# A change to a kernel

A Trainium2 kernel in raw Bass. Each change is traced through the code before it is run; then its result is given, and at the end why.

## The inputs

The reference program's inputs, by name, type and shape:

~~~text
x: float32 [8, 128, 128]
ctx_768: float32 [8, 128, 96]
L0_attn_W_in: float32 [128, 684]
L0_attn_W_out: float32 [256, 128]
L0_attn_dt_bias: float32 [4]
L0_attn_D_param: float32 [4]
L0_attn_Bn_g: float32 [64]
L0_attn_Bn_b: float32 [64]
L0_attn_Cn_g: float32 [64]
L0_attn_Cn_b: float32 [64]
L0_xattn_w_q: float32 [128, 1024]
L0_xattn_w_kv: float32 [96, 2048]
L0_xattn_w_out: float32 [1024, 128]
L0_xattn_b_out: float32 [128]
L0_ffn_w1: float32 [8, 512, 128]
L0_ffn_w2: float32 [8, 128, 256]
L0_ffn_router_w: float32 [8, 128]
L1_attn_W_qkv: float32 [384, 128]
L1_attn_b_qkv: float32 [384]
L1_attn_W_out: float32 [128, 128]
L1_attn_b_out: float32 [128]
L1_xattn_Wq: float32 [128, 1024]
L1_xattn_Wk: float32 [96, 1024]
L1_xattn_Wv: float32 [96, 1024]
L1_xattn_Wo: float32 [1024, 128]
L1_xattn_bo: float32 [128]
L1_xattn_q_down: float32 [128, 32]
L1_xattn_q_up: float32 [32, 1024]
L1_xattn_q_alpha: float32 [1]
L1_xattn_k_down: float32 [96, 32]
L1_xattn_k_up: float32 [32, 1024]
L1_xattn_k_alpha: float32 [1]
L1_xattn_v_down: float32 [96, 32]
L1_xattn_v_up: float32 [32, 1024]
L1_xattn_v_alpha: float32 [1]
L1_xattn_o_down: float32 [1024, 32]
L1_xattn_o_up: float32 [32, 128]
L1_xattn_o_alpha: float32 [1]
L1_xattn_Wk_ipa: float32 [96, 1024]
L1_xattn_Wv_ipa: float32 [96, 1024]
L1_ffn_w_router: float32 [128, 8]
L1_ffn_w_gating: float32 [128, 8]
L1_ffn_w_gate: float32 [8, 128, 512]
L1_ffn_w_up: float32 [8, 128, 512]
L1_ffn_w_down: float32 [8, 512, 128]
~~~

## The kernel

This version passes the check below. Parts that the changes do not touch are left out, as marked.

~~~python
from contextlib import ExitStack
import numpy as np
import concourse.bass as bass
from concourse import mybir
F32 = mybir.dt.float32
BF16 = mybir.dt.bfloat16
F32R = mybir.dt.float32r
ALU = mybir.AluOpType
ACT = mybir.ActivationFunctionType
AX = mybir.AxisListType.X
P = 128
NB = 8
D = 128
DC = 96
EPS = 1e-5
# ... lines 16 to 26 left out
DI = 256
SH = 4
NS = 64
NA = 32
class Order:
    def __init__(self, eng, sem, i=0, per=0):
        self.eng, self.sem, self.i, self.per, self.n = eng, sem, i, per, 0
    def mark(self, ins):
        ins.then_inc(self.sem, 1)
        self.n += 1
        return self.n
    def wait(self, n=None):
        self.eng.wait_ge(self.sem, self.i * self.per + (self.n if n is None else n))
    def after(self, ins):
        self.mark(ins)
        self.wait()
    def close(self):
        assert self.n == self.per, f"the body has {self.n} ordered steps"
def bc(ap, shape):
    return ap.to_broadcast(list(shape))
class Program:
    def __init__(self, nc, ctx, early_ctx, cross0_ctx, a, out):
        self.nc, self.ctx, self.a, self.out = nc, ctx, a, out
        sb, self.sb = self.sbuf, self.sbuf
        self.bank = [ctx.enter_context(nc.psum_tensor(f"bank{n}", [P, 512], F32)) for n in range(8)]
        self.x = sb("x", [P, NB + 1, D])
        self.ctx_t = sb("ctx_t", [DC, NB + 1, P])
        self.ident = sb("ident", [P, P])
        self.ident_bf = sb("ident_bf", [P, P], BF16)
        self.sel = sb("sel", [P, NH, P], BF16)
        self.live_sems = []
        self.neg_half = sb("neg_half", [P, NB])
        self.zero = sb("zero", [P, 1])
# ... lines 60 to 72 left out
        self.ssm = {"w_in": early("ss_w_in", [P, 2 * DI + 2 * NS + 3 * SH + NA]), "gb": early("ss_gb", [P, 2, 2, NS]),
                    "dtb": early("ss_dtb", [P, SH]), "dpar": early("ss_dpar", [P, SH]), "w_out": early("ss_w_out", [P, 2, D])}
# ... lines 75 to 77 left out
    def wait_loads(self, eng, group):
        eng.wait_ge(self.in_sem[group], self.in_count[group])
    def sbuf(self, name, shape, dt=F32, ctx=None, side="left"):
        return (ctx or self.ctx).enter_context(self.nc.sbuf_tensor("sb_" + name, shape, dt, side=side))
    def sems(self, prefix, names):
        got = [self.nc.alloc_semaphore(name=f"{prefix}_{n}") for n in names.split()]
        self.live_sems += got
        return got
# ... lines 86 to 93 left out
def load_first_weights(pg, sp, fold0):
    a, ssm = pg.a, pg.ssm
# ... lines 96 to 101 left out
def load_later_weights(pg, sp):
    a, sw = pg.a, pg.self_w
    pg.load(sp, "w_out", pg.ssm["w_out"][:, :, :], a["L0_attn_W_out"].rearrange("(t p) d -> p t d", p=P))
    for c in range(1, NCH):
        pg.load(sp, "sel", pg.sel[32 * c:32 * c + 32, :, :], pg.sel[0:32, :, :])
# ... lines 107 to 109 left out
    pg.load(sp, "self", sw["bo"][:, :], a["L1_attn_b_out"].partition_broadcast(P))
    bqk = a["L1_attn_b_qkv"][0:2 * D].rearrange("(k t c w) -> c w k t", k=2, t=NH // NCH, c=NCH)
    with pg.nc.allow_non_contiguous_dma("biases of the queries and keys, one per partition"):
        for c in range(NCH):
# ... lines 114 to 146 stand in the diff
                                        fill=1.0, base=-part * NH, pattern=[[-1, NH], [0, P]],
                                        channel_multiplier=1).then_inc(const_done, 1)
        @block.vector
        def _(dve):
            dve.wait_ge(iota_done, 1)
# ... lines 152 to 166 stand in the diff
                act.wait_ge(ctx_tr, 4 * h + 4)
# ... lines 168 to 197 stand in the diff
    def __init__(self, pg, ctx):
        self.pg = pg
        (self.c_high_done, self.c_low_done, self.ones_done, self.wvt_ready, self.wvt_copied, self.g_ready, self.g_high_done,
         self.g_low_done, self.vo_ready, self.vo_read, self.vo_read_dve) = pg.sems("fo", (
            "c_high c_low ones_done wv_transposed wv_t_copied g_ready g_high g_low vo_ready vo_copied vo_copied_late"))
        sb = lambda n, s, dt=F32: pg.sbuf(f"c0_{n}", s, dt, ctx=ctx, side="right")
# ... lines 204 to 207 left out
        self.g_ps, self.vo_ps = pg.bank[6:8], pg.bank[0:6]
    def batches(self, t, h):
        return t[:, 4 * h:4 * h + 4, :].rearrange("c b k -> c (b k)")
    def scalar_context(self, h):
        self.pg.nc.scalar.copy(self.batches(self.c_high, h), self.pg.bank[h][0:DC, :]).then_inc(self.c_high_done, 1)
    def vector_context(self, dve, h):
        dve.wait_ge(self.c_high_done, h + 1)
        self.pg.nc.vector.tensor_tensor(self.batches(self.c_low, h), self.pg.bank[h][0:DC, :], self.batches(self.c_high, h),
                                        ALU.subtract).then_inc(self.c_low_done, 1)
# ... lines 217 to 219 left out
    def tensor_transposes(self, pe):
        self.pg.wait_loads(pe, "fold0")
        for t in range(NT):
            mm = self.pg.nc.tensor.transpose(self.g_ps[t // 4][:, (t % 4) * P:(t % 4) * P + DC], self.wv[:, t * P:(t + 1) * P],
                                             self.pg.ident[0:DC, 0:DC])
            if t % 4 == 3:
                mm.then_inc(self.wvt_ready, 1)
    def scalar_transposes(self, act):
        for k in range(2):
            act.wait_ge(self.wvt_ready, k + 1)
            self.pg.nc.scalar.copy(self.wv_t[:, 4 * k:4 * k + 4, :],
                                   self.g_ps[k][:, :].rearrange("p (t c) -> p t c", t=4)[:, :, 0:DC]).then_inc(self.wvt_copied, 1)
    def tensor_products(self, pe, k):
        pe.wait_ge(self.wvt_copied, 2)
        if k:
            pe.wait_ge(self.g_low_done, 2)
        for t in range(4 * k, 4 * k + 4):
            for g in range(2):
                rows = slice(64 * g, 64 * g + 64)
                mm = self.pg.nc.tensor.matmul(self.g_ps[g][0:DC, (t % 4) * P:(t % 4 + 1) * P], self.wv_t[rows, t, :],
                                              self.wo[rows, t, :], start=True, stop=True)
                if t % 4 == 3:
                    mm.then_inc(self.g_ready, 1)
    def product_bank(self, n):
        return self.g_ps[n % 2][0:DC, :].rearrange("c (h d) -> c h d", d=D)
    def scalar_products(self, act, k):
        for n in (2 * k, 2 * k + 1):
            act.wait_ge(self.g_ready, n + 1)
            self.pg.nc.scalar.copy(self.g_high[:, heads_of(n), :], self.product_bank(n)).then_inc(self.g_high_done, 1)
    def vector_products(self, dve, k):
        for n in (2 * k, 2 * k + 1):
            dve.wait_ge(self.g_high_done, n + 1)
            self.pg.nc.vector.tensor_tensor(self.g_low[:, heads_of(n), :], self.product_bank(n), self.g_high[:, heads_of(n), :],
                                            ALU.subtract).then_inc(self.g_low_done, 1)
    def tensor_values(self, pe, k):
        b, heads = k // 4, slice(4 * (k % 4), 4 * (k % 4) + 4)
        if k >= len(self.vo_ps):
            pe.wait_ge(self.vo_read, k - len(self.vo_ps) + 1)
        for i, (cp, gp) in enumerate(((self.c_low, self.g_high), (self.c_high, self.g_low), (self.c_high, self.g_high))):
            mm = self.pg.nc.tensor.matmul(self.vo_ps[k % len(self.vo_ps)][:, :], cp[:, b, :],
                                          gp[:, heads, :].rearrange("c h d -> c (h d)"), start=(i == 0), stop=(i == 2))
        mm.then_inc(self.vo_ready, 1)
    def scalar_values(self, act, k):
        act.wait_ge(self.vo_ready, k + 1)
        self.pg.nc.scalar.copy(self.pg.vo0[:, k // 4, 4 * (k % 4):4 * (k % 4) + 4, 0:D],
                               self.vo_ps[k % len(self.vo_ps)][:, :].rearrange("p (h d) -> p h d", d=D)).then_inc(self.vo_read, 1)
    def vector_values(self, dve, k):
        dve.wait_ge(self.vo_ready, k + 1)
        self.pg.nc.vector.tensor_copy(self.pg.vo0[:, k // 4, 4 * (k % 4):4 * (k % 4) + 4, 0:D],
                                      self.vo_ps[k % len(self.vo_ps)][:, :].rearrange("p (h d) -> p h d", d=D)).then_inc(self.vo_read_dve, 1)
class FoldLowRank:
    NI = NB * IPA
    def __init__(self, pg, ctx):
        self.pg, self.w = pg, pg.cross_w[1]
        self.alpha_scaled, self.ready, self.read, self.zeroed = pg.sems("fl", "alpha_scaled ready read zeroed")
        sb = lambda n, s: pg.sbuf(f"fl_{n}", s, ctx=ctx)
# ... lines 276 to 290 left out
        pg, w, nc = self.pg, self.w, self.pg.nc
# ... lines 292 to 312 left out
        pg, w, nc, u = self.pg, self.w, self.pg.nc, f"{c}{h}"
# ... lines 314 to 348 left out
    def scalar_image(self, act):
        act.wait_ge(self.ready, self.count["image"])
        act.wait_ge(self.zeroed, 2)
# ... lines 352 to 357 left out
    def scalar_product(self, act, c, h):
# ... lines 359 to 361 left out
        self.pg.nc.scalar.copy(self.half(c, h), self.bank(u)[0:rows, :]).then_inc(self.read, 1)
    def scalar_wq_t(self, act, h):
        u = f"wq_t{h}"
        act.wait_ge(self.ready, self.count[u])
        self.pg.nc.scalar.copy(self.wq_t[:, 4 * h:4 * h + 4, :].rearrange("p t d -> p (t d)"), self.bank(u)[:, :]).then_inc(self.read, 1)
    def gpsimd_zeros(self, pool):
        for t in self.img2:
            self.pg.nc.gpsimd.memset(t[:, :, :, :], 0.0).then_inc(self.zeroed, 1)
# ... lines 370 to 396 left out
def alibi_chunk(pg, c, done):
    for r in range(HPC):
        slope = -float(np.float32(2.0 ** (-8.0 * (NCH * r + c) / NH)))
# ... lines 400 to 419 stand in the diff
        bst = sb("bst", [P, NB, 2, 6])
        bmv = sb("bmv", [P, NB, 2, 2])
        bve = sb("bve", [P, 2 * NB])
        brs = sb("brs", [P, 2 * NB])
        half2 = sb("half2", [P, 2 * NB])
# ... lines 425 to 435 stand in the diff
        turns = sb("turns", [P, 2, NB * NA])
        rem = sb("rem", [P, 2, NB * NA])
        trig = room[:, 3 * 512:4 * 512].rearrange("p (k b n) -> p k b n", k=2, b=NB)
        r0 = sb("r0", [P, NB, NA])
        r1 = sb("r1", [P, NB, NA])
        r2 = sb("r2", [P, NB, NA])
        r3 = sb("r3", [P, NB, NA])
# ... lines 443 to 448 stand in the diff
            pg.wait_loads(sp, "w_in")
            load_later_weights(pg, sp)
        @block.gpsimd
        def _(pool):
            nc.gpsimd.memset(half2[:, :], -0.5).then_inc(masks0, 1)
# ... lines 454 to 461 stand in the diff
                nc.gpsimd.affine_select(out=m[:, :], in_=m[:, :], compare_op=op, fill=fill, base=base,
                                        pattern=[[step, P]], channel_multiplier=mul).then_inc(masks_done, 1)
            fold0.gpsimd_ones()
            pool.wait_ge(bc_var_ready, 1)
# ... lines 466 to 556 stand in the diff
            o.wait()
            for b in range(NB):
                for k in range(2):
                    o.mark(V.bn_aggr(bmv[:, b, k, :], bst[:, b, k, :]))
            o.wait()
            V.tensor_scalar(bve[:, :], bmv[:, :, :, 1].rearrange("p b k -> p (b k)"), EPS, None,
                            ALU.add).then_inc(bc_var_ready, 1)
            dve.wait_ge(sp_ln, 1)
            o.after(V.scalar_tensor_tensor(pu[:, :, :, :].rearrange("p b k h -> p (b k h)"), u[:, :, :, :].rearrange("p b k h -> p (b k h)"),
                                           0.0, lu[:, :, :, :].rearrange("p b k h -> p (b k h)"), ALU.max, ALU.add))
            dt = pu[:, :, 0, :]
            o.mark(V.tensor_scalar(au[:, :, 1, :], pu[:, :, 1, :], -1.0, -1e-4, ALU.mult, ALU.min))
            o.after(V.tensor_reduce(dtm[:, :, 0], dt, AX, ALU.add))
# ... lines 570 to 582 stand in the diff
            o.wait()
            o.after(V.tensor_scalar(turns[:, :, :], turns[:, :, :], MAGIC, None, ALU.add))
            o.after(V.tensor_scalar(turns[:, :, :], turns[:, :, :], -MAGIC, None, ALU.add))
            for k in range(2):
                o.mark(V.scalar_tensor_tensor(rem[:, k, :], turns[:, k, :], -HI, ph, ALU.mult, ALU.add))
            o.wait()
            o.after(V.scalar_tensor_tensor(rem[:, :, :].rearrange("p k n -> p (k n)"), turns[:, :, :].rearrange("p k n -> p (k n)"),
                                           -(TP - HI), rem[:, :, :].rearrange("p k n -> p (k n)"), ALU.mult, ALU.add))
# ... lines 591 to 596 stand in the diff
            o.after(V.tensor_tensor(bn[:, :, :, :], bn[:, :, :, :],
                                    bc(brs[:, :].rearrange("p (b k) -> p b k", b=NB).unsqueeze(3), [P, NB, 2, NS]), ALU.mult))
# ... lines 599 to 604 stand in the diff
                ev = bn[:, :, k, 0:NS:2]
                od = bn[:, :, k, 1:NS:2]
                o.mark(V.tensor_tensor(r0[:, :, :], ev, cos, ALU.mult))
                o.mark(V.tensor_tensor(r1[:, :, :], od, sin, ALU.mult))
                o.mark(V.tensor_tensor(r2[:, :, :], ev, sin, ALU.mult))
                o.after(V.tensor_tensor(r3[:, :, :], od, cos, ALU.mult))
                o.mark(V.tensor_tensor(br[:, :, k, 0:NS:2], r0[:, :, :], r1[:, :, :], ALU.subtract))
# ... lines 612 to 624 stand in the diff
    w_out = pg.ssm["w_out"]
    with ExitStack() as ctx:
        low_rank_weights(pg, ctx)
        fold = FoldLowRank(pg, ctx)
        (bc_in, rl_in, bct_ready, bct_copied, cb_ready, lg_ready, cbm_done, e_done, g_done, xs_done, own_done, y_ready,
         summed, y_done, yt_ready, yt_copied, o_ready, x_done) = pg.sems("sm", (
            "bc_in rl_in bct_ready bct_copied cb_ready decay_sum_ready cb_masked decay_done mix_ready xs_done own_done y_ready "
            "summed y_done yt_ready yt_copied out_ready x_done"))
        two = lambda n, s: [pg.sbuf(f"sm_{n}{p}", s, ctx=ctx) for p in range(2)]
        bcs, bct = two("bcs", [P, 3 * NS]), two("bct", [NS, 2, P])
# ... lines 635 to 641 left out
        def _(sp):
# ... lines 643 to 645 left out
        def _(pool):
            for n in range(NB):
# ... lines 648 to 651 left out
                nc.gpsimd.tensor_copy(bcs[n % 2][:, 0:2 * NS], br[:, n].rearrange("p k n -> p (k n)")).then_inc(bc_in, 1)
                nc.gpsimd.tensor_copy(bcs[n % 2][:, 2 * NS:], br[:, n, 0, :]).then_inc(bc_in, 1)
        @block.tensor
        def _(pe):
            def transpose_bc(n, p):
                pe.wait_ge(bc_in, 2 * n + 2)
                for k in range(2):
                    nc.tensor.transpose(bc_ps[p][:, k * P:(k + 1) * P], bcs[p][:, k * NS:k * NS + P],
                                        pg.ident[:, :]).then_inc(bct_ready, 1)
            def sum_decays(n, p):
                pe.wait_ge(rl_in, SH * (n + 1))
# ... lines 663 to 701 left out
        def _(act):
            def copy_bct(n, p):
                act.wait_ge(bct_ready, 2 * n + 2)
                nc.scalar.copy(bct[p][:, :, :].rearrange("n k l -> n (k l)"), bc_ps[p][0:NS, 0:2 * P]).then_inc(bct_copied, 1)
            def exp(n, p):
                act.wait_ge(lg_ready, n + 1)
                nc.scalar.activation(e[p][:, :, :].rearrange("p h l -> p (h l)"), lg_ps[p][:, :], ACT.Exp).then_inc(e_done, 1)
            def triangle_decays(n, p):
                if n >= 2:
                    act.wait_ge(lg_ready, n - 1)
                for h in range(SH):
                    nc.scalar.mul(rl[p][:, h, :], upper[:, :], logd[:, n, h:h + 1]).then_inc(rl_in, 1)
# ... lines 714 to 720 left out
            def turn(j, p, ahead, nxt):
# ... lines 722 to 725 left out
                nc.scalar.copy(yt[p][:, :, :].rearrange("p t l -> p (t l)"), y_ps[p][:, DI:2 * DI]).then_inc(yt_copied, 1)
# ... lines 727 to 733 left out
        def _(dve):
            V = nc.vector
            def weigh_x(n, p):
                xn = zx[:, n, DI:2 * DI].rearrange("p (h n) -> p h n", h=SH)
                V.tensor_tensor(xs[p][:, :, :], xn, bc(past[:, n].unsqueeze(2), [P, SH, NS]), ALU.mult).then_inc(xs_done, 1)
                V.tensor_tensor(t1[p][:, :, :], xn, bc(now[:, n].unsqueeze(2), [P, SH, NS]), ALU.mult).then_inc(own_done, 1)
            def mask_bc(n, p):
                dve.wait_ge(cb_ready, n + 1)
                V.tensor_tensor(cbm[p][:, :], bc_ps[p][:, 256:384], strict[:, :], ALU.mult).then_inc(cbm_done, 1)
            def mix(n, p):
                dve.wait_ge(e_done, n + 1)
                dve.wait_ge(cbm_done, n + 1)
                V.tensor_tensor(g[p][:, :, :], e[p][:, :, :], bc(cbm[p][:, :].unsqueeze(1), [P, SH, P]), ALU.mult).then_inc(g_done, 1)
# ... lines 747 to 751 left out
            def turn(j, p, ahead, nxt):
# ... lines 753 to 755 left out
                V.tensor_tensor(t, y_ps[p][:, 0:DI], t, ALU.add).then_inc(summed, 1)
                dve.wait_ge(summed, j + 1)
                V.tensor_tensor(y[p][:, :], t, zx[:, j, 0:DI], ALU.mult).then_inc(y_done, 1)
# ... lines 759 to 769 left out
    sb = lambda n, s: pg.sbuf(f"c1_{n}", s)
    w = {n: sb(n, [P if n in "qo" else DC, INNER]) for n in "qkvo"}
    w["o"] = w["o"][:, :].rearrange("p (t d) -> p t d", t=NT)
    w["bias"] = sb("bias", [P, D])
# ... lines 774 to 796 left out
    w, sb = pg.cross_w[1], lambda n, s: pg.sbuf(n, s, ctx=ctx)
# ... lines 798 to 811 left out
def cross_attention(pg, layer, side, ffn):
# ... lines 813 to 815 left out
    with ExitStack() as ctx:
        (split_ready, var_ready, rstd_ready, norm_order, xn_ready, proj_ready, proj_read, wvt_ready, wvt_copied, g_ready,
         g_high_done, g_low_done, c_high_done, c_low_done, ones_done, s_ready, s_read, nm_ready, st_ready, exp_done, av_ready,
         rinv_done, o_done, img_out_added, half_done, sum_order, x_done, last_sum) = pg.sems(f"ca{layer}", (
# ... lines 820 to 822 left out
        if layer:
            (img_ready, img_max, img_order, img_shifted, img_exp, p2_ready) = pg.sems("ca1_image", (
                "scores_ready max_done order shifted exp_done p_ready"))
        sb = lambda n, s, dt=F32: pg.sbuf(f"ca{layer}_{n}", s, dt, ctx=ctx, side=side)
        some = lambda k, n, s, dt=F32: [sb(f"{n}{p}", s, dt) for p in range(k)]
        st, mv, ve, rs = sb("st", [P, NB, 6]), sb("mv", [P, NB, 2]), sb("ve", [P, NB]), sb("rs", [P, NB])
        xn, xt = some(2, "xn", [P, D]), some(2, "xt", [P, P])
# ... lines 830 to 875 left out
        before = {u: max([count[v] for v in uses[:i] if bank_of(v) == bank_of(u)], default=0) for i, u in enumerate(uses)}
        block = ctx.enter_context(nc.Block())
        @block.sync
        def _(sp):
# ... lines 880 to 886 left out
        def _(pool):
# ... lines 888 to 928 left out
                nc.gpsimd.tensor_tensor(total[:, 0, :], total[:, 0, :], w["bias"][:, :], ALU.add).then_inc(sum_order, 1)
# ... lines 930 to 938 left out
                    nc.gpsimd.tensor_tensor(pg.x[:, LAST, :], pg.x[:, LAST, :], w["bias"][:, :], ALU.add).then_inc(last_sum, 1)
# ... lines 940 to 951 left out
        def _(pe):
# ... lines 953 to 1145 left out
        def _(act):
# ... lines 1147 to 1237 left out
        def _(dve):
# ... lines 1239 to 1379 left out
        self.pg, self.w = pg, pg.cross_w[1]
# ... lines 1381 to 1389 left out
    def tensor_values(self, pe):
        pe.wait_ge(self.qk_copied, 1)
        for t in range(NT):
            mm = self.pg.nc.tensor.matmul(self.ps[:, t * 64:(t + 1) * 64], self.w["o"][:, t, :],
                                          self.w["img2"][0][:, t, :, :].rearrange("p g n -> p (g n)"), start=True, stop=True)
        mm.then_inc(self.vw_ready, 1)
    def tensor_transposes(self, pe, half):
        pe.wait_ge(self.vw_copied, 1)
        if half:
            pe.wait_ge(self.vt_copied, 1)
        for b in range(4 * half, 4 * half + 4):
            mm = self.pg.nc.tensor.transpose(self.vt_ps[0:NH * IPA, (b % 4) * P:(b % 4 + 1) * P],
                                             self.vwb[:, b, :, :].rearrange("p h k -> p (h k)"), self.pg.ident[:, :])
        mm.then_inc(self.vt_ready, 1)
# ... lines 1404 to 1407 left out
    def scalar_values(self, act):
        act.wait_ge(self.vw_ready, 1)
        self.pg.nc.scalar.copy(self.vwb[:, :, :, :], self.ps[:, :].rearrange("p (h b k) -> p b h k", h=NH, b=NB)).then_inc(self.vw_copied, 1)
    def scalar_transposes(self, act, half):
        act.wait_ge(self.vt_ready, half + 1)
        self.pg.nc.scalar.copy(self.w["vw"][:, 4 * half:4 * half + 4, :].rearrange("n b d -> n (b d)"),
                               self.vt_ps[0:NH * IPA, :]).then_inc(self.vt_copied, 1)
def self_attention(pg):
# ... lines 1416 to 1420 left out
    with ExitStack() as ctx:
# ... lines 1422 to 1429 left out
        sb = lambda n, s, dt=F32: pg.sbuf(f"sa_{n}", s, dt, ctx=ctx, side="right")
# ... lines 1431 to 1434 left out
        st, mv, ve, rs = sb("st", [P, NB, 6]), sb("mv", [P, NB, 2]), sb("ve", [P, NB]), sb("rs", [P, NB])
        xn, xt = some(2, "xn", [P, D]), some(2, "xt", [P, P])
# ... lines 1437 to 1439 left out
        av_sb, rinv, on, ot = sb("av_sb", [P, NCH * P]), sb("rinv", [P, NH]), sb("on", [P, D]), sb("ot", [P, P])
# ... lines 1441 to 1451 left out
        def _(pool):
# ... lines 1453 to 1471 left out
        def _(pe):
# ... lines 1473 to 1620 left out
        def _(act):
# ... lines 1622 to 1678 left out
        def _(dve):
# ... lines 1680 to 1776 left out
class FeedForward:
    EARLY = NB - 2
    def __init__(self, pg, layer, ctx, side):
        self.pg, self.layer = pg, layer
# ... lines 1781 to 1793 left out
        sb = lambda n, s, dt=F32: pg.sbuf(f"ff{layer}_{n}", s, dt, ctx=ctx, side=side)
        two = lambda n, s, dt=F32: [sb(f"{n}{p}", s, dt) for p in range(2)]
        self.st, self.mv, self.ve, self.rs = sb("st", [P, NB, 6]), sb("mv", [P, NB, 2]), sb("ve", [P, NB]), sb("rs", [P, NB])
        self.xn, self.xt = two("xn", [P, D]), sb("xt", [P, NB, P])
# ... lines 1798 to 1805 left out
    def sync_load(self, sp, e):
        a, p = self.pg.a, e % 2
        w_in = (self.w_in_even, self.w_in_odd)[p]
# ... lines 1809 to 1828 left out
        V = self.pg.nc.vector
# ... lines 1830 to 1886 left out
        sb = lambda n, s, dt=F32: self.pg.sbuf(f"ff{layer}_{n}", s, dt, ctx=ctx, side=side)
        self.high, self.low = self.high + [sb("high1", [P, 2, F], F32R)], self.low + [sb("low1", [P, 2, F], F32R)]
        self.cw = sb("cw", [P, NE, NB])
        self.lg, self.mx, self.sm, self.pr = (sb("lg", [P, NB, K, NE]), sb("mx", [P, NB, K]), sb("sm", [P, NB, K]),
                                              sb("pr", [P, NB, K, NE]))
# ... lines 1892 to 1896 left out
        bank = self.pg.bank
# ... lines 1898 to 1901 left out
    def weights_low(self, eng, compute, n):
# ... lines 1903 to 1907 left out
        else:
            compute.tensor_tensor(self.low[p][:, :, :].rearrange("p g f -> p (g f)"), self.wt_ps[0][:, 0:2 * F],
                                  self.high[p][:, :, :].rearrange("p g f -> p (g f)"), ALU.subtract).then_inc(self.w_low, 1)
# ... lines 1911 to 1936 left out
    def tensor(self, pe, last_sum):
        pg, layer, nc, K, FT, EARLY, BK = self.pg, self.layer, self.pg.nc, self.K, self.FT, self.EARLY, self.BK
        PER, TB, F = 2 * FT, HALF // P, FT * P
        xt, xs, w_router, down, high, low, h = self.xt, self.xs, self.w_router, self.down, self.high, self.low, self.h
# ... lines 1941 to 1943 left out
        down_copied, lg_read, lg_ready, late_copied, xt_copied, low_ready = (
# ... lines 1945 to 1994 left out
        if not layer:
            pe.wait_ge(late_copied, 1)
            nc.tensor.transpose(self.router_ps, self.w_nat[:, :], pg.ident[0:NE, 0:NE]).then_inc(self.router_t_ready, 1)
# ... lines 1998 to 2021 left out
    def scalar(self, act):
        pg, layer, nc, K, FT, EARLY, BK = self.pg, self.layer, self.pg.nc, self.K, self.FT, self.EARLY, self.BK
# ... lines 2024 to 2029 left out
        def weights_high(e):
            p = e % 2
            if layer:
# ... lines 2033 to 2035 left out
                nc.scalar.copy(high[p][:, :, :], self.gate_up[p][:, :, :]).then_inc(w_high, 1)
            else:
# ... lines 2038 to 2040 left out
                nc.scalar.copy(high[p][:, :, :].rearrange("p g f -> p (g f)"), wt_ps[0][:, 0:2 * F]).then_inc(w_high, 1)
                act.wait_ge(wt_ready, 2 * e)
                nc.scalar.copy(down[p][:, :, :].rearrange("p t d -> p (t d)"), wt_ps[1][:, 0:F]).then_inc(down_copied, 1)
# ... lines 2044 to 2058 left out
        if not layer:
            act.wait_ge(self.router_t_ready, 1)
            nc.scalar.copy(self.w_router[:, :], self.router_ps).then_inc(self.router_t_copied, 1)
# ... lines 2062 to 2066 left out
        nc.scalar.activation(lg[:, :, :, :], lg[:, :, :, :], ACT.Exp).then_inc(e_done, 1)
# ... lines 2068 to 2072 left out
    def vector(self, dve):
        pg, layer, nc, K, FT, EARLY, BK = self.pg, self.layer, self.pg.nc, self.K, self.FT, self.EARLY, self.BK
        PER, TB, F = 2 * FT, HALF // P, FT * P
        s, h, cw, lg, mx, sm, pr, rank, gt, eq, lower = (self.s, self.h, self.cw, self.lg, self.mx, self.sm, self.pr, self.rank,
# ... lines 2077 to 2080 left out
        order_sem = self.order_sem
        o, V = Order(dve, order_sem), nc.vector
        cw_be = cw[:, :, :].rearrange("p e b -> p b e")
        def router_shift():
# ... lines 2085 to 2090 left out
            V.tensor_tensor(lg[:, :, :, :], lg[:, :, :, :], bc(mx[:, :, :].unsqueeze(3), [P, NB, K, NE]),
                            ALU.subtract).then_inc(sub_done, 1)
# ... lines 2093 to 2121 left out
        def add(e, n):
# ... lines 2123 to 2125 left out
            for b in range(TB):
                ins = V.scalar_tensor_tensor(pg.x[:, n * TB + b, :], y_ps[n][:, b * D:(b + 1) * D],
# ... lines 2128 to 2145 left out
def store(pg):
    nc = pg.nc
    with ExitStack() as ctx:
        out_done, = pg.sems("st", "out_done")
        block = ctx.enter_context(nc.Block())
        @block.sync
        def _(sp):
            sp.dma_start(pg.out.rearrange("b l d -> l b d"), pg.x[:, 0:NB, :]).then_inc(out_done, 16)
            sp.wait_ge(out_done, 16)
def decoder(nc, a, out):
    with ExitStack() as ctx:
        early_ctx, cross0_ctx = ExitStack(), ExitStack()
# ... lines 2158 to 2165 stand in the diff
        early_ctx.close()
        pg.recycle_sems()
        with ExitStack() as ffn_ctx:
            cross_attention(pg, 0, "right", FeedForward(pg, 0, ffn_ctx, "left"))
# ... lines 2170 to 2201 left out
~~~

## The check

Each version is built for the chip and then run in the instruction-level simulator with its race detector on. The run must end, and the outputs must be finite and agree with the reference within bounds. A version can fail by a data race, a semaphore race, a deadlock, NaN or inf, wrong values, a read of memory that it has not written, or a refusal by the build. The simulator fills memory that was never written with NaN and refuses most reads of bytes that still belong to an earlier tile.

## Change 1, to the kernel above

~~~diff
--- before.py
+++ after.py
@@ -114,33 +114,41 @@
             for k in range(2):
                 pg.load(sp, "self", sw["bqk"][32 * c:32 * c + D // NH, k, :], bqk[c][:, k, :])
     load_cross1_weights(pg, sp)
-def setup(pg, fold0):
+def setup(pg, fold0, norm):
     nc, a = pg.nc, pg.a
     with ExitStack() as ctx:
-        x_in, ctx_in, zeroed, bias_zeroed, const_done, ctx_tr, ctx_cp, iota_done, dist_done = pg.sems(
-            "su", "x_in ctx_in zeroed bias_zeroed const_done ctx_transposed ctx_copied iota_done dist_done")
+        (x_in, ctx_in, zeroed, bias_zeroed, const_done, half_done, ctx_tr, ctx_cp, iota_done, dist_done, order_sem, var_ready,
+         rstd_ready, xn_ready) = pg.sems("su", (
+            "x_in ctx_in zeroed bias_zeroed const_done half_done ctx_transposed ctx_copied iota_done dist_done order var_ready "
+            "rstd_ready xn_ready"))
+        st, mv, ve, rs, xn = norm
         ctx_sb = pg.sbuf("ctx_sb", [P, NB, DC], ctx=ctx)
         block = ctx.enter_context(nc.Block())
         @block.sync
         def _(sp):
+            for h in range(2):
+                sp.dma_start(pg.x[:, 4 * h:4 * h + 4, :], a["x"].rearrange("b l d -> l b d")[:, 4 * h:4 * h + 4, :]).then_inc(x_in, 16)
             sp.dma_start(ctx_sb[:, :, :], a["ctx_768"].rearrange("b k c -> k b c")).then_inc(ctx_in, 16)
-            sp.dma_start(pg.x[:, 0:NB, :], a["x"].rearrange("b l d -> l b d")).then_inc(x_in, 16)
             load_first_weights(pg, sp, fold0)
-            sp.wait_ge(x_in, 16)
+            sp.wait_ge(x_in, 32)
         @block.gpsimd
         def _(pool):
+            nc.gpsimd.memset(pg.neg_half[:, :], -0.5).then_inc(half_done, 1)
             nc.gpsimd.iota(pg.dist_i[:, :], pattern=[[-1, P]], base=0, channel_multiplier=1).then_inc(iota_done, 1)
-            for t in (pg.ident[:, :], pg.ident_bf[:, :], pg.sel[0:32, :, :]):
+            for t in (pg.ident[:, :], pg.ident_bf[:, :]):
                 nc.gpsimd.memset(t, 0.0).then_inc(zeroed, 1)
             nc.gpsimd.memset(pg.self_w["bqk"][:, :, :], 0.0).then_inc(bias_zeroed, 1)
-            nc.gpsimd.memset(pg.neg_half[:, :], -0.5).then_inc(const_done, 1)
             nc.gpsimd.memset(pg.zero[:, :], 0.0).then_inc(const_done, 1)
             nc.gpsimd.memset(pg.x[:, NB, :], 0.0).then_inc(const_done, 1)
             nc.gpsimd.memset(pg.ctx_t[:, NB, :], 0.0).then_inc(const_done, 1)
-            pool.wait_ge(zeroed, 3)
+            pool.wait_ge(zeroed, 2)
             for t in (pg.ident, pg.ident_bf):
                 nc.gpsimd.affine_select(out=t[:, :], in_=t[:, :], compare_op=ALU.not_equal, fill=1.0,
                                         base=0, pattern=[[-1, P]], channel_multiplier=1).then_inc(const_done, 1)
+            pool.wait_ge(half_done, 1)
+            pool.wait_ge(var_ready, 1)
+            nc.gpsimd.tensor_tensor(rs[:, :], ve[:, :], pg.neg_half[:, :], ALU.pow).then_inc(rstd_ready, 1)
+            nc.gpsimd.memset(pg.sel[0:32, :, :], 0.0).then_inc(const_done, 1)
             for part in range(2):
                 pool.wait_ge(const_done, 6 + part)
                 nc.gpsimd.affine_select(out=pg.sel[0:32, :, :], in_=pg.sel[0:32, :, :], compare_op=ALU.not_equal,
@@ -152,15 +160,30 @@
             nc.vector.tensor_copy(pg.dist[:, :], pg.dist_i[:, :]).then_inc(dist_done, 1)
             dve.wait_ge(dist_done, 1)
             nc.vector.scalar_tensor_tensor(pg.dist[:, :], pg.dist[:, :], -1.0, pg.dist[:, :], ALU.mult, ALU.max).then_inc(dist_done, 1)
-            for h in range(2):
-                fold0.vector_context(dve, h)
+            o = Order(dve, order_sem)
+            for b in range(NB):
+                if b % 4 == 0:
+                    dve.wait_ge(x_in, 4 * b + 16)
+                o.mark(nc.vector.bn_stats(st[:, b, :], pg.x[:, b, :]))
+            for b in range(NB):
+                o.wait(b + 1)
+                o.mark(nc.vector.bn_aggr(mv[:, b, :], st[:, b, :]))
+            o.wait()
+            nc.vector.tensor_scalar(ve[:, :], mv[:, :, 1], EPS, None, ALU.add).then_inc(var_ready, 1)
+            dve.wait_ge(rstd_ready, 1)
+            for b in range(NB):
+                nc.vector.tensor_scalar(xn[:, b, :], pg.x[:, b, :], mv[:, b, 0:1], rs[:, b:b + 1],
+                                        ALU.subtract, ALU.mult).then_inc(xn_ready, 1)
         @block.tensor
         def _(pe):
-            pe.wait_ge(const_done, 6)
+            pe.wait_ge(const_done, 5)
             pe.wait_ge(ctx_in, 16)
             for b in range(NB):
                 nc.tensor.transpose(pg.bank[b // 4][0:DC, (b % 4) * P:(b % 4 + 1) * P], ctx_sb[:, b, :],
                                     pg.ident[:, :]).then_inc(ctx_tr, 1)
+            for b in range(NB):
+                pe.wait_ge(xn_ready, b + 1)
+                nc.tensor.transpose(pg.bank[2 + b // 4][:, (b % 4) * P:(b % 4 + 1) * P], xn[:, b, :], pg.ident[:, :])
         @block.scalar
         def _(act):
             for h in range(2):
@@ -168,30 +191,16 @@
                 nc.scalar.copy(pg.ctx_t[:, 4 * h:4 * h + 4, :].rearrange("c b k -> c (b k)"),
                                pg.bank[h][0:DC, :]).then_inc(ctx_cp, 1)
                 fold0.scalar_context(h)
-def norm_all(pg, dve, order, st, mv, ve, var_ready, rstd_ready, rs, xn, xn_ready):
-    nc = pg.nc
-    for b in range(NB):
-        order.mark(nc.vector.bn_stats(st[:, b, :], pg.x[:, b, :]))
-    for b in range(NB):
-        order.wait(b + 1)
-        order.mark(nc.vector.bn_aggr(mv[:, b, :], st[:, b, :]))
-    order.wait()
-    nc.vector.tensor_scalar(ve[:, :], mv[:, :, 1], EPS, None, ALU.add).then_inc(var_ready, 1)
-    dve.wait_ge(rstd_ready, 1)
-    for b in range(NB):
-        nc.vector.tensor_scalar(xn[:, b, :], pg.x[:, b, :], mv[:, b, 0:1], rs[:, b:b + 1],
-                                ALU.subtract, ALU.mult).then_inc(xn_ready, 1)
 def norm_all_buffers(pg, ctx, name):
-    return (pg.sbuf(f"{name}_st", [P, NB, 6], ctx=ctx), pg.sbuf(f"{name}_mv", [P, NB, 2], ctx=ctx),
-            pg.sbuf(f"{name}_ve", [P, NB], ctx=ctx), pg.sbuf(f"{name}_rs", [P, NB], ctx=ctx),
-            pg.sbuf(f"{name}_xn", [P, NB, D], ctx=ctx))
-def state_space(pg, ctx, fold0):
+    sb = lambda n, s: pg.sbuf(f"{name}_{n}", s, ctx=ctx, side="right")
+    return sb("st", [P, NB, 6]), sb("mv", [P, NB, 2]), sb("ve", [P, NB]), sb("rs", [P, NB]), sb("xn", [P, NB, D])
+def state_space(pg, ctx, fold0, xn):
     sb = lambda n, s: pg.sbuf(f"ss_{n}", s, ctx=ctx)
     zx, br = sb("zx", [P, NB, 2 * DI]), sb("br", [P, NB, 2, NS])
     logd, past, now = (sb(n, [P, NB, SH]) for n in ("logd", "past", "now"))
     upper, strict, after = (sb(n, [P, P]) for n in ("upper", "strict", "after"))
     ssm = zx, br, logd, past, now, upper, strict, after
-    state_space_project(pg, fold0, *ssm)
+    state_space_project(pg, fold0, xn, *ssm)
     return ssm
 class FoldOutputs:
     USES = 4 * NB
@@ -400,20 +409,19 @@
         pg.nc.gpsimd.tensor_scalar(pg.alibi_bf[:, c, r, :], pg.dist[:, :], slope, None, ALU.mult).then_inc(done, 1)
         if c % 2:
             pg.nc.gpsimd.tensor_scalar(pg.alibi[:, c // 2, r, :], pg.dist[:, :], slope, None, ALU.mult).then_inc(done, 1)
-def state_space_project(pg, fold0, zx, br, logd, past, now, upper, strict, after):
+def state_space_project(pg, fold0, xn, zx, br, logd, past, now, upper, strict, after):
     nc, a = pg.nc, pg.a
     NBC = 2 * NS + 3 * SH + NA
     AN = 2 * NS + 3 * SH
     with ExitStack() as ctx:
-        (var_ready, rstd_ready, xn_ready, xt_ready, xt_copied, zx_ready, small_ready, zx_copied,
-         small_copied, bc_var_ready, bc_rstd_ready, masks0, masks_done, order_sem, sp_in, sp_exp, sp_one, sp_ln, sg_done,
-         phase_in, phase_ready, trig_in, trig_done, adt_ready, dec_done, shift_in, shifted, silu_done) = pg.sems("sp", (
-            "var_ready rstd_ready xn_ready xt_ready xt_copied zx_ready small_ready zx_copied "
-            "small_copied bc_var_ready bc_rstd_ready masks_zeroed masks_done order softplus_in softplus_exp softplus_one "
-            "softplus_ln sigmoid_done phase_in phase_ready trig_in trig_done adt_ready decay_done shift_in shifted silu_done"))
+        (xt_copied, zx_ready, small_ready, zx_copied,
+         small_copied, bc_var_ready, bc_rstd_ready, masks0, masks_done, order_sem, sp_in, sp_exp, sp_ln, table_loaded,
+         phase_in, phase_ready, trig_in, trig_done, adt_ready, shift_in, shifted, silu_done) = pg.sems("sp", (
+            "xt_copied zx_ready small_ready zx_copied "
+            "small_copied bc_var_ready bc_rstd_ready masks_zeroed masks_done order softplus_in softplus_exp "
+            "softplus_ln table_loaded phase_in phase_ready trig_in trig_done adt_ready shift_in shifted silu_done"))
         sb = lambda n, s: pg.sbuf("sp_" + n, s, ctx=ctx)
         w_in, gb, dtb, dpar = (pg.ssm[n] for n in ("w_in", "gb", "dtb", "dpar"))
-        st, mv, ve, rs, xn = norm_all_buffers(pg, ctx, "sp")
         xt = sb("xt", [P, NB, P])
         room = pg.shared[:, :, :].rearrange("p c k -> p (c k)")
         sm = room[:, 0:NB * NBC].rearrange("p (b n) -> p b n", b=NB)
@@ -425,11 +433,10 @@
         bn = xn[:, :, :].rearrange("p b (k n) -> p b k n", k=2)
         shift = sb("shift", [P, P])
         u = sb("u", [P, NB, 2, SH])
-        au = sb("au", [P, NB, 2, SH])
-        eu = sb("eu", [P, NB, 2, SH])
+        au = sb("au", [P, NB, 3, SH])
+        eu = sb("eu", [P, NB, 3, SH])
         lu = sb("lu", [P, NB, 2, SH])
         pu = sb("pu", [P, NB, 2, SH])
-        tr = sb("tr", [P, NB, SH])
         te = sb("te", [P, NB, SH])
         dtm = sb("dtm", [P, NB, 1])
         ang = sb("ang", [P, NB, NA])
@@ -443,6 +450,8 @@
         sh_in = sb("sh_in", [P, 2, NB * SH])
         cb = sb("cb", [P, NB, NS])
         cbd = sb("cbd", [P, NB, 1])
+        small_ps = pg.bank[4], pg.bank[5], pg.bank[0], pg.bank[1]
+        LATE = 8
         block = ctx.enter_context(nc.Block())
         @block.sync
         def _(sp):
@@ -454,8 +463,6 @@
             for m in (upper, strict, after):
                 nc.gpsimd.memset(m[:, :], 1.0).then_inc(masks0, 1)
             nc.gpsimd.memset(shift[:, :], 0.0).then_inc(masks0, 1)
-            pool.wait_ge(var_ready, 1)
-            nc.gpsimd.tensor_tensor(rs[:, :], ve[:, :], pg.neg_half[:, :], ALU.pow).then_inc(rstd_ready, 1)
             pool.wait_ge(masks0, 5)
             for m, base, mul, step, op, fill in ((upper, 0, -1, 1, ALU.is_ge, 0.0), (strict, 0, -1, 1, ALU.is_gt, 0.0),
                                                  (after, -1, 1, -1, ALU.is_gt, 0.0), (shift, -1, 1, -1, ALU.not_equal, 1.0)):
@@ -466,91 +473,98 @@
             nc.gpsimd.tensor_tensor(brs[:, :], bve[:, :], half2[:, :], ALU.pow).then_inc(bc_rstd_ready, 1)
         @block.tensor
         def _(pe):
-            for b in range(NB):
-                pe.wait_ge(xn_ready, b + 1)
-                nc.tensor.transpose(pg.bank[b // 4][:, (b % 4) * P:(b % 4 + 1) * P], xn[:, b, :],
-                                    pg.ident[:, :]).then_inc(xt_ready, 1)
-            fold0.tensor_transposes(pe)
-            pg.wait_loads(pe, "w_in")
-            for b in range(NB):
+            def project_small(b):
                 pe.wait_ge(xt_copied, b // 4 + 1)
+                if b == 4:
+                    pe.wait_ge(fold0.c_low_done, 2)
+                mm = nc.tensor.matmul(small_ps[b // 2][:, (b % 2) * NBC:(b % 2 + 1) * NBC], xt[:, b, :], w_in[:, 2 * DI:],
+                                      start=True, stop=True)
+                if b % 2:
+                    mm.then_inc(small_ready, 1)
+            def project_zx(b):
+                pe.wait_ge(xt_copied, 2)
                 if b >= 2:
                     pe.wait_ge(zx_copied, b - 1)
                 nc.tensor.matmul(pg.bank[2 + b % 2][:, :], xt[:, b, :], w_in[:, 0:2 * DI],
                                  start=True, stop=True).then_inc(zx_ready, 1)
-                if b >= 2:
-                    pe.wait_ge(small_copied, b - 1)
-                nc.tensor.matmul(pg.bank[4 + b % 2][:, 0:NBC], xt[:, b, :], w_in[:, 2 * DI:],
-                                 start=True, stop=True).then_inc(small_ready, 1)
-                if b in (2, 5):
-                    fold0.tensor_products(pe, b // 3)
-            pe.wait_ge(fold0.c_low_done, 2)
+            fold0.tensor_transposes(pe)
+            pg.wait_loads(pe, "w_in")
+            for b in range(NB):
+                project_small(b)
+            project_zx(0)
+            project_zx(1)
+            fold0.tensor_products(pe, 0)
+            project_zx(2)
+            pe.wait_ge(masks_done, 4)
+            pe.wait_ge(phase_in, 1)
+            pe.wait_ge(small_copied, 4)
+            nc.tensor.matmul(pg.bank[4][:, 0:NB * NA], upper[:, :], ang[:, :, :].rearrange("p b n -> p (b n)"),
+                             start=True, stop=True).then_inc(phase_ready, 1)
+            project_zx(3)
+            project_zx(4)
+            fold0.tensor_products(pe, 1)
+            for b in range(5, NB):
+                project_zx(b)
+            pe.wait_ge(shift_in, 2)
             pe.wait_ge(fold0.g_low_done, 4)
-            for k in range(6):
+            nc.tensor.matmul(pg.bank[7][:, 0:2 * NB * SH], shift[:, :], sh_in[:, :, :].rearrange("p k n -> p (k n)"),
+                             start=True, stop=True).then_inc(shifted, 1)
+            for k in range(fold0.USES):
                 if k == 2:
                     pe.wait_ge(zx_copied, NB)
                 if k == 4:
-                    pe.wait_ge(small_copied, NB)
-                fold0.tensor_values(pe, k)
-            pe.wait_ge(masks_done, 4)
-            pe.wait_ge(phase_in, 1)
-            nc.tensor.matmul(pg.bank[6][:, 0:NB * NA], upper[:, :], ang[:, :, :].rearrange("p b n -> p (b n)"),
-                             start=True, stop=True).then_inc(phase_ready, 1)
-            pe.wait_ge(shift_in, 2)
-            nc.tensor.matmul(pg.bank[7][:, 0:2 * NB * SH], shift[:, :], sh_in[:, :, :].rearrange("p k n -> p (k n)"),
-                             start=True, stop=True).then_inc(shifted, 1)
-            for k in range(6, fold0.USES):
+                    pe.wait_ge(trig_in, 1)
                 fold0.tensor_values(pe, k)
         @block.scalar
         def _(act):
-            for h in range(2):
-                act.wait_ge(xt_ready, 4 * h + 4)
-                nc.scalar.copy(xt[:, 4 * h:4 * h + 4, :].rearrange("p b l -> p (b l)"),
-                               pg.bank[h][:, :]).then_inc(xt_copied, 1)
-            fold0.scalar_transposes(act)
-            for b in range(NB):
+            def copy_zx(b):
                 act.wait_ge(zx_ready, b + 1)
                 nc.scalar.copy(zx[:, b, :], pg.bank[2 + b % 2][:, :]).then_inc(zx_copied, 1)
-                if b in (3, 6):
-                    fold0.scalar_products(act, b // 3 - 1)
-            act.wait_ge(sp_in, 1)
+            for h in range(2):
+                nc.scalar.copy(xt[:, 4 * h:4 * h + 4, :].rearrange("p b l -> p (b l)"), pg.bank[2 + h][:, :]).then_inc(xt_copied, 1)
+            fold0.scalar_transposes(act)
+            nc.scalar.activation(eu[:, 0, 0, 0:1], pg.zero[:, :], ACT.Exp).then_inc(table_loaded, 1)
+            act.wait_ge(table_loaded, 1)
+            act.wait_ge(sp_in, 2)
             nc.scalar.activation(eu[:, :, :, :], au[:, :, :, :], ACT.Exp, scale=-1.0).then_inc(sp_exp, 1)
             act.wait_ge(sp_exp, 1)
-            nc.scalar.activation(lu[:, :, :, :], eu[:, :, :, :], ACT.Ln, bias=1.0).then_inc(sp_ln, 1)
-            for k in range(3):
-                fold0.scalar_values(act, k)
+            nc.scalar.activation(lu[:, :, :, :], eu[:, :, 0:2, :], ACT.Ln, bias=1.0).then_inc(sp_ln, 1)
+            copy_zx(0)
+            copy_zx(1)
+            fold0.scalar_products(act, 0)
+            for b in range(2, 5):
+                copy_zx(b)
             act.wait_ge(adt_ready, 1)
             nc.scalar.activation(sh_in[:, 0, :], logd[:, :, :].rearrange("p b h -> p (b h)"), ACT.Exp).then_inc(shift_in, 1)
-            act.wait_ge(sg_done, 1)
-            nc.scalar.activation(te[:, :, :], tr[:, :, :], ACT.Sigmoid).then_inc(dec_done, 1)
-            for k in range(3, 9):
+            fold0.scalar_products(act, 1)
+            for b in range(5, NB):
+                copy_zx(b)
+            for k in range(4):
                 fold0.scalar_values(act, k)
             act.wait_ge(trig_in, 1)
             nc.scalar.activation(trig[:, :, :, :].rearrange("p k b n -> p (k b n)"),
                                  rem[:, :, :].rearrange("p k n -> p (k n)"), ACT.Sin).then_inc(trig_done, 1)
             act.wait_ge(zx_copied, NB)
             nc.scalar.activation(zx[:, :, 0:DI], zx[:, :, 0:DI], ACT.Silu).then_inc(silu_done, 1)
-            for k in range(9, fold0.USES - 6):
+            for k in range(4, fold0.USES - LATE):
                 fold0.scalar_values(act, k)
         @block.vector
         def _(dve):
             o = Order(dve, order_sem)
             V = nc.vector
-            norm_all(pg, dve, o, st, mv, ve, var_ready, rstd_ready, rs, xn, xn_ready)
-            for b in range(NB):
-                dve.wait_ge(small_ready, b + 1)
-                V.tensor_copy(sm[:, b, :], pg.bank[4 + b % 2][:, 0:NBC]).then_inc(small_copied, 1)
-                if b in (3, 6):
-                    fold0.vector_products(dve, b // 3 - 1)
-            dve.wait_ge(small_copied, NB)
+            for h in range(2):
+                fold0.vector_context(dve, h)
+            for k in range(4):
+                dve.wait_ge(small_ready, k + 1)
+                V.tensor_copy(sm[:, 2 * k:2 * k + 2, :], small_ps[k][:, 0:2 * NBC].rearrange("p (b n) -> p b n", b=2)).then_inc(small_copied, 1)
+            dve.wait_ge(small_copied, 4)
             pg.wait_loads(dve, "ssm_par")
+            V.tensor_copy(au[:, :, 2, :], sm[:, :, 2 * NS + 2 * SH:AN]).then_inc(sp_in, 1)
             V.tensor_tensor(u[:, :, 0, :], sm[:, :, 2 * NS:2 * NS + SH],
                             bc(dtb[:, :].unsqueeze(1), [P, NB, SH]), ALU.add).then_inc(order_sem, 1)
             o.n += 1
             o.after(V.tensor_copy(u[:, :, 1, :], sm[:, :, 2 * NS + SH:2 * NS + 2 * SH]))
-            V.scalar_tensor_tensor(au[:, :, :, :].rearrange("p b k h -> p (b k h)"), u[:, :, :, :].rearrange("p b k h -> p (b k h)"),
-                                   -1.0, u[:, :, :, :].rearrange("p b k h -> p (b k h)"), ALU.mult, ALU.max).then_inc(sp_in, 1)
-            V.tensor_copy(tr[:, :, :], sm[:, :, 2 * NS + 2 * SH:AN]).then_inc(sg_done, 1)
+            V.scalar_tensor_tensor(au[:, :, 0:2, :], u[:, :, :, :], -1.0, u[:, :, :, :], ALU.mult, ALU.max).then_inc(sp_in, 1)
             for b in range(NB):
                 for k in range(2):
                     o.mark(V.bn_stats(bst[:, b, k, :], sm[:, b, k * NS:(k + 1) * NS]))
@@ -570,13 +584,15 @@
             V.tensor_tensor(logd[:, :, :], au[:, :, 1, :], dt, ALU.mult).then_inc(adt_ready, 1)
             o.after(V.tensor_scalar(dtm[:, :, :], dtm[:, :, :], 1.0 / SH, None, ALU.mult))
             V.tensor_tensor(ang[:, :, :], sm[:, :, AN:], bc(dtm[:, :, :], [P, NB, NA]), ALU.mult).then_inc(phase_in, 1)
-            dve.wait_ge(dec_done, 1)
+            o.after(V.tensor_scalar(te[:, :, :], eu[:, :, 2, :], 1.0, None, ALU.add))
+            o.after(V.reciprocal(te[:, :, :], te[:, :, :]))
             o.after(V.tensor_tensor(now[:, :, :], te[:, :, :], dt, ALU.mult))
             V.tensor_tensor(sh_in[:, 1, :].rearrange("p (b h) -> p b h", b=NB), dt, now[:, :, :],
                             ALU.subtract).then_inc(shift_in, 1)
+            fold0.vector_products(dve, 0)
             MAGIC, TP = 1.5 * 2.0 ** 23, 2 * np.pi
             HI = 6.28125
-            ph = pg.bank[6][:, 0:NB * NA]
+            ph = pg.bank[4][:, 0:NB * NA]
             dve.wait_ge(phase_ready, 1)
             for k in range(2):
                 o.mark(V.tensor_scalar(turns[:, k, :], ph, 1 / TP, 0.25 * k, ALU.mult, ALU.add))
@@ -591,6 +607,7 @@
             o.after(V.tensor_scalar(rem[:, 1, :], rem[:, 1, :], TP / 4, None, ALU.add))
             PI = float(np.nextafter(np.float32(np.pi), np.float32(0)))
             V.tensor_scalar(rem[:, :, :], rem[:, :, :], PI, -PI, ALU.min, ALU.max).then_inc(trig_in, 1)
+            fold0.vector_products(dve, 1)
             dve.wait_ge(bc_rstd_ready, 1)
             o.after(V.tensor_tensor(bn[:, :, :, :], sm[:, :, 0:2 * NS].rearrange("p b (k n) -> p b k n", k=2),
                                     bc(bmv[:, :, :, 0:1], [P, NB, 2, NS]), ALU.subtract))
@@ -599,6 +616,10 @@
             for k, op in ((0, ALU.mult), (1, ALU.add)):
                 o.after(V.tensor_tensor(bn[:, :, :, :], bn[:, :, :, :],
                                         bc(gb[:, k:k + 1, :, :], [P, NB, 2, NS]), op))
+            dve.wait_ge(shifted, 1)
+            nd = pg.bank[7][:, 0:2 * NB * SH].rearrange("p (k b h) -> p k b h", k=2, b=NB)
+            o.after(V.tensor_tensor(past[:, :, :], nd[:, 0], now[:, :, :], ALU.mult))
+            o.mark(V.tensor_tensor(past[:, :, :], nd[:, 1], past[:, :, :], ALU.add))
             dve.wait_ge(trig_done, 1)
             sin, cos = trig[:, 0, :, :], trig[:, 1, :, :]
             for k in range(2):
@@ -612,13 +633,9 @@
                 o.after(V.tensor_tensor(br[:, :, k, 1:NS:2], r2[:, :, :], r3[:, :, :], ALU.add))
             o.after(V.tensor_tensor(cb[:, :, :], br[:, :, 0, :], br[:, :, 1, :], ALU.mult))
             o.after(V.tensor_reduce(cbd[:, :, 0], cb[:, :, :], AX, ALU.add))
-            dve.wait_ge(shifted, 1)
-            nd = pg.bank[7][:, 0:2 * NB * SH].rearrange("p (k b h) -> p k b h", k=2, b=NB)
-            o.after(V.tensor_tensor(past[:, :, :], nd[:, 0], now[:, :, :], ALU.mult))
-            o.mark(V.tensor_tensor(past[:, :, :], nd[:, 1], past[:, :, :], ALU.add))
             o.after(V.tensor_tensor(now[:, :, :], now[:, :, :], bc(cbd[:, :, :], [P, NB, SH]), ALU.mult))
             o.after(V.tensor_tensor(now[:, :, :], now[:, :, :], bc(dpar[:, :].unsqueeze(1), [P, NB, SH]), ALU.add))
-            for k in range(fold0.USES - 6, fold0.USES):
+            for k in range(fold0.USES - LATE, fold0.USES):
                 fold0.vector_values(dve, k)
 def state_space_mix(pg, zx, br, logd, past, now, upper, strict, after):
     nc = pg.nc
@@ -2158,8 +2175,9 @@
         pg = Program(nc, ctx, early_ctx, cross0_ctx, a, out)
         with ExitStack() as fold_ctx:
             fold0 = FoldOutputs(pg, fold_ctx)
-            setup(pg, fold0)
-            ssm = state_space(pg, early_ctx, fold0)
+            norm = norm_all_buffers(pg, fold_ctx, "sp")
+            setup(pg, fold0, norm)
+            ssm = state_space(pg, early_ctx, fold0, norm[-1])
         w0 = pg.cross_w[0]
         w0["q"], w0["k"] = (pg.sbuf(f"c0_{n}", [P if n == "q" else DC, INNER], ctx=cross0_ctx, side="right") for n in "qk")
         state_space_mix(pg, *ssm)
~~~

### Trace

1. The hunks, in order.
- `setup`: new semaphores. `x` arrives by two DMAs on `x_in`, and the `sel` memset moves behind the `pow`. The layer norm (`st, mv, ve, rs, xn`) and eight transposes into banks 2 and 3 move in, and `vector_context` moves out.
- `norm_all` is removed. `norm_all_buffers` allocates on the right side, and `state_space` takes `xn`.
- `state_space_project` semaphores: `xt_ready`, `sp_one`, `sg_done`, `dec_done` and others go, `table_loaded` comes.
- `au` and `eu` grow to [P, 8, 3, 4] and `tr` goes. `small_ps` is banks 4, 5, 0, 1, and `LATE = 8`.
- Pool: the `pow` leaves this block.
- PE, ACT and DVE bodies are reordered. Small projections go two per bank, the phase moves to bank 4, the sigmoid becomes exp, add, reciprocal, and the split of folded values moves from 26/6 to 24/8.
- `past` is computed earlier.
- `decoder`: `norm` is allocated in `fold_ctx`.

2. `const_done`. Pool increments it for `zero`, `x[:, NB]` and `ctx_t[:, NB]` (3), then for two `affine_select`s (5), then for the `sel` memset (6). Each Q7 core takes its instructions in order and completion needs all eight, so value 5 means both identities exist. `pool.wait_ge(const_done, 6 + part)` asks for 6 at part 0, the `sel` memset, and for 7 at part 1. `zeroed` has two increments and a wait for 2. The counts agree.

3. `x_in`. Two SP DMAs each add 16. DVE waits `4 * b + 16`, which is 16 at b=0 and 32 at b=4. Can 16 be reached without the first half having landed? The Trainium skill, DMA page, says that two DMAs in flight on one semaphore can fill each other's count, and that the same queue does not order their completion. Nothing waits between the two starts. The wait for 16 is therefore ambiguous: `bn_stats` for b=0 may read `x` early. The wait for 32 is sound. This is a possible semaphore race, and whether it shows depends on DMA completion order.

4. Norm in `setup`. The `bn_stats` marks give 1..8 and the `bn_aggr` at b waits for b+1. `o.wait()` reaches 16, and then `ve` raises `var_ready`. Pool waits on `half_done` and `var_ready` before `pow`, and DVE waits on `rstd_ready`. Pool's earlier waits depend only on itself, so there is no cycle. PE waits `xn_ready` b+1 before each transpose. ACT reads banks 2 and 3 only in the next block, across the end of this one, the same boundary that `ident` and `dist` cross.

5. Small projections. NBC = 128 + 12 + 32 = 172, and two of them take 344 of 512 columns. Both matmuls of a bank use `start=True`, which clears bits and not data, and neither accumulates further. Banks 0 and 1 hold the transposed context. At b=4 PE waits `c_low_done` 2, from `vector_context`, which itself waited on `c_high_done`, so both readers are finished. DVE takes `small_ready` 1..4 and raises `small_copied` to 4.

6. The projections into banks 2 and 3. `project_zx(0)` waits `xt_copied` 2, after ACT has read banks 2 and 3. Later trips wait `zx_copied` b-1: 1 at b=2, 4 at b=5, 6 at b=7. ACT copies 0, 1, products 0, then 2, 3, 4, products 1, then 5, 6, 7. `tensor_products(1)` needs `g_low_done` 2 from `vector_products(0)`, whose `g_high_done` came from products 0. No cycle appears here.

7. The phase. Before bank 4 is rewritten PE waits `masks_done` 4, `phase_in` and `small_copied` 4. DVE reaches `phase_in` through `sp_ln`, and ACT raises `sp_ln` before it needs any `zx` copy. It closes. The shift matmul into bank 7 waits `shift_in` 2 and `g_low_done` 4. The latter follows `vector_products(1)`, behind `trig_in`, which needs only `phase_ready`, already issued.

8. The sigmoid. `au[:, :, 2, :]` holds the raw value and raises `sp_in`; the absolute values raise it to 2, and ACT waits for 2. Exp with scale -1 gives exp(-x), then DVE computes 1/(1+exp(-x)), with `o.after` between steps. The Ln reads only `eu[:, :, 0:2, :]`. The warming Exp reads `pg.zero`, and its output is overwritten after `table_loaded`. The values are right.

9. `past` reads `now` after the ordered product and before `now` is rescaled, and it waits for `shifted`. Its input is bank 7 and one SBUF tensor per instruction. It closes.

10. Space. `xn` and its companions move from one side to the other and are alive in `project` either way. The net growth there is 128 bytes per partition (`au` and `eu` add 256, `tr` gives back 128). No sum is needed.

11. The folded values, first trips. `USES = 4 * NB` = 32 and `vo_ps` is banks 0..5. Uses 0 and 1 go to banks 0 and 1, whose small results are copied. Uses 2 and 3 wait `zx_copied` 8. Use 4 waits `trig_in`, after the last read of `ph`. Use 5 takes bank 5, already copied.

12. The folded values, later trips. Does the reuse wait survive the new split? The line is `pe.wait_ge(self.vo_read, k - len(self.vo_ps) + 1)`, that is `vo_read >= k - 5`.
- Only `scalar_values` increments `vo_read`; `vector_values` increments `vo_read_dve`.
- ACT runs `range(4)` and then `range(4, fold0.USES - LATE)`, k = 0..23, so `vo_read` ends at 24.
- PE at k=6 waits for 1, at k=16 for 11, at k=29 for 24, all reachable.
- PE at k=30 waits for 25 and at k=31 for 26. Neither value is ever reached.

13. The old split gave ACT k = 0..25, so `vo_read` ended at 26, exactly what k=31 needed. `LATE = 6` equals the number of banks, and 8 exceeds it by two. Banks 0 and 1 of uses 30 and 31 are those of uses 24 and 25, which DVE now reads. `tensor_values` is printed whole and has no wait or branch on `vo_read_dve`.

14. Who is stuck? DVE serves k=24..29 and then waits in `vector_values(30)` for `vo_ready` 31. PE cannot issue use 30. ACT has finished its list and has no further `vo_read` increment. PE and DVE wait forever, on every schedule.

15. Ranking. The `x_in` wait for 16 comes earlier in time but depends on two DMAs completing out of step, and on how the detector treats one issuing queue. The shortfall of `vo_read` (24 against 25) is certain. The forecast is a deadlock in the state-space projection block at folded use 30, with the `x_in` semaphore race as the main alternative.

Verdict before the run: it deadlocks (chance of passing: 3 in 100).

### Result

The version failed with a semaphore race.

~~~text
SemaphoreRace: DVE (I-101) waits for semaphore $120 su_x_in >= 16, which can be met by SP (I-52) (incremented it to 16) and also by SP (I-53) (incremented it to 32): on hardware the wait may pass after either.
~~~

## Trying a fix

Step 3 found it: I-52 and I-53 are the two `x` loads, both on `su_x_in`, and the DVE wait for 16 at `b == 0` can be met by either. Each half needs its own semaphore. Steps 12 and 13 give the second fault, `vo_read` short, mended here with `vo_read_dve`.

~~~diff
--- before.py
+++ after.py
@@ -118,7 +118,7 @@
     nc, a = pg.nc, pg.a
     with ExitStack() as ctx:
-        (x_in, ctx_in, zeroed, bias_zeroed, const_done, half_done, ctx_tr, ctx_cp, iota_done, dist_done, order_sem, var_ready,
+        (x_in, x_late, ctx_in, zeroed, bias_zeroed, const_done, half_done, ctx_tr, ctx_cp, iota_done, dist_done, order_sem, var_ready,
          rstd_ready, xn_ready) = pg.sems("su", (
-            "x_in ctx_in zeroed bias_zeroed const_done half_done ctx_transposed ctx_copied iota_done dist_done order var_ready "
+            "x_in x_late ctx_in zeroed bias_zeroed const_done half_done ctx_transposed ctx_copied iota_done dist_done order var_ready "
             "rstd_ready xn_ready"))
         st, mv, ve, rs, xn = norm
@@ -128,8 +128,10 @@
         def _(sp):
             for h in range(2):
-                sp.dma_start(pg.x[:, 4 * h:4 * h + 4, :], a["x"].rearrange("b l d -> l b d")[:, 4 * h:4 * h + 4, :]).then_inc(x_in, 16)
+                sp.dma_start(pg.x[:, 4 * h:4 * h + 4, :],
+                             a["x"].rearrange("b l d -> l b d")[:, 4 * h:4 * h + 4, :]).then_inc((x_in, x_late)[h], 16)
             sp.dma_start(ctx_sb[:, :, :], a["ctx_768"].rearrange("b k c -> k b c")).then_inc(ctx_in, 16)
             load_first_weights(pg, sp, fold0)
-            sp.wait_ge(x_in, 32)
+            sp.wait_ge(x_in, 16)
+            sp.wait_ge(x_late, 16)
         @block.gpsimd
         def _(pool):
@@ -164,5 +166,5 @@
             for b in range(NB):
                 if b % 4 == 0:
-                    dve.wait_ge(x_in, 4 * b + 16)
+                    dve.wait_ge((x_in, x_late)[b // 4], 16)
                 o.mark(nc.vector.bn_stats(st[:, b, :], pg.x[:, b, :]))
             for b in range(NB):
@@ -205,4 +207,5 @@
 class FoldOutputs:
     USES = 4 * NB
+    LATE = 8
     def __init__(self, pg, ctx):
         self.pg = pg
@@ -264,5 +267,9 @@
         b, heads = k // 4, slice(4 * (k % 4), 4 * (k % 4) + 4)
         if k >= len(self.vo_ps):
-            pe.wait_ge(self.vo_read, k - len(self.vo_ps) + 1)
+            n, early = k - len(self.vo_ps) + 1, self.USES - self.LATE
+            if n <= early:
+                pe.wait_ge(self.vo_read, n)
+            else:
+                pe.wait_ge(self.vo_read_dve, n - early)
         for i, (cp, gp) in enumerate(((self.c_low, self.g_high), (self.c_high, self.g_low), (self.c_high, self.g_high))):
             mm = self.pg.nc.tensor.matmul(self.vo_ps[k % len(self.vo_ps)][:, :], cp[:, b, :],
@@ -452,5 +459,5 @@
         cbd = sb("cbd", [P, NB, 1])
         small_ps = pg.bank[4], pg.bank[5], pg.bank[0], pg.bank[1]
-        LATE = 8
+        LATE = fold0.LATE
         block = ctx.enter_context(nc.Block())
         @block.sync
~~~

Each half of `x` now has one DMA on one semaphore, so 16 has a single meaning. PE asks `vo_read` for at most 24 at k=29, then `vo_read_dve` for 1 and 2 at k=30 and 31, which DVE supplies from k=24 and 25 without needing those uses. One more semaphore brings the two blocks to 37, the number before the change. What remains is the risk of an unseen race or build refusal in the reordered bodies. Chance of passing: 84 in 100.

The patched version passed the check.

The run confirms that the patched version passes, though it was not run on a chip. The patch cures the race: each half of `x` has its own semaphore, and DVE still starts on the first half without waiting for the second. `LATE = 8` also stays, so no part of the change is given up. The `vo_read_dve` hunk was not tested alone, so the run does not prove that it was needed.

## Why change 1 failed

The rule that decides the case is that, when a wait counts a DMA's increment, an increment which it does not count must be ordered after the wait or after the increments that it counts. The second `x` load is ordered after neither, and the Trainium skill's DMA page says that engine completions of a later DMA can fill the count of an earlier one. Two DMAs in flight may share a semaphore when every wait asks for their full total; a wait for one of them alone needs a semaphore of its own. In the passing kernel before the change, one DMA fed `x_in`, and the only wait was for its full 16.

That page records stale reads from this on trn2, so a chip is exposed: `bn_stats` could read blocks 0 to 3 before they land. This kernel was not run on one.

The second fault has its own rule, which comes from the code: a wait that guards a bank's reuse must ask for a count that the program reaches, and reaches only after the bank's previous use has been read.

The trace in hindsight. Step 3 found the pair and the wait, but called it "a possible semaphore race" and added that "whether it shows depends on DMA completion order". Step 15 repeated that and put the deadlock first as certain. The assumption was that the detector needs out-of-step completion. The message shows the increments in issue order, 16 then 32, and still fails. The check looks at which increments can meet a wait, and the two starts with no wait between them are fixed in the code on every schedule. The DVE wait also precedes folded use 30 by a whole block, so it is met first.

The arithmetic of steps 12 to 14 holds on recount: ACT serves k=0..23, `vo_read` ends at 24, and k=30 needs 25. That hang was not run, since the race ended the run. The patched version does not have it: for k=30 and 31 `tensor_values` waits on `vo_read_dve` for 1 and 2, with `LATE` held in the class.

To carry over. When one load is split into several DMAs on one semaphore, check each wait for less than the total: if the DMAs are in flight together, it is a semaphore race on every schedule, and it ranks ahead of a certain hang that lies later in the program.
